# A change to a kernel

A Trainium2 kernel in Tile for eight cores. Each change is traced through the code before it is run; then its result is given, and at the end why.

## The inputs

From the reference program:

~~~python
kernel_name = 'mk_adaln_ffn_d1_seqx_r2_c54201'
_drawn_inputs = setup_float32
def setup_float32(seed: int=0):
    np.random.seed(seed)
    _w = jnp.asarray
    def _rec_inputs():
        import jax
        import jax.numpy as jnp
        _rk = jax.random.key(0)
        x = -0.000125 + 0.9999 * jax.random.normal(jax.random.fold_in(_rk, 1), (8, 512, 1024), jnp.float32)
        _lenS = 512 - jax.random.randint(jax.random.fold_in(_rk, 7), (8,), 0, max(1, 512 // 4) + 1, jnp.int32)
        _lenS2 = 512 - jax.random.randint(jax.random.fold_in(_rk, 8), (8,), 0, max(1, 512 // 4) + 1, jnp.int32)
        cond_2048 = 0.000782532 + 0.100527 * jax.random.normal(jax.random.fold_in(_rk, 11), (8, 1024), jnp.float32)
        return (x, cond_2048)
    x, cond_2048 = _rec_inputs()
    def _L0_cond_setup():
        import jax, jax.numpy as jnp
        import numpy as np
        key = jax.random.key(0)
        k1, k2, k3 = jax.random.split(key, 3)
        B, L, D, K = (4, 2048, 1024, 4)
        x = jax.random.normal(k1, (B, L, D), dtype=jnp.float32)
        w = jax.random.normal(k2, (K, 1, D), dtype=jnp.float32) * 0.1
        b = jax.random.normal(k3, (D,), dtype=jnp.float32) * 0.1
        return {'x': x, 'w': w, 'b': b}
    _L0_cond_all = _L0_cond_setup()
    _L0_cond_in = {k: v for k, v in _L0_cond_all.items() if k in ('b',)}
    del _L0_cond_all
    def _L0_ffn_setup():
        import jax, jax.numpy as jnp
        import numpy as np
        B, S, H, E = (2, 2048, 1024, 8)
        key = jax.random.key(0)
        k1, k2, k3 = jax.random.split(key, 3)
        x = jax.random.normal(k1, (B, S, H), dtype=jnp.float32)
        w_router = jax.random.normal(k2, (E, H), dtype=jnp.float32) * (1.0 / np.sqrt(H))
        w_experts = jax.random.normal(k3, (E, H, H), dtype=jnp.float32) * (1.0 / np.sqrt(H))
        return {'x': x, 'w_router': w_router, 'w_experts': w_experts}
    _L0_ffn_all = _L0_ffn_setup()
    _L0_ffn_in = {k: v for k, v in _L0_ffn_all.items() if k in ('w_router', 'w_experts')}
    del _L0_ffn_all
    return {'x': x, 'cond_2048': cond_2048, 'L0_cond_b': _L0_cond_in['b'], 'L0_ffn_w_router': _L0_ffn_in['w_router'], 'L0_ffn_w_experts': _L0_ffn_in['w_experts']}
def setup_float32(seed=0):
    import zlib
    import numpy as np
    out = dict(_drawn_inputs(seed))
    spreads = {}
    factors = {}
    for name, (base, spread) in spreads.items():
        noise = np.random.default_rng([zlib.crc32(name.encode()), seed]).standard_normal(out[name].shape)
        drawn = base * np.exp(spread * noise) if base else spread * noise
        out[name] = jnp.asarray(drawn.astype(out[name].dtype))
    for name, factor in factors.items():
        out[name] = (out[name] * factor).astype(out[name].dtype)
    return out
def setup_inputs():
    return {k: jnp.asarray(v).astype(jnp.bfloat16) for k, v in setup_float32(0).items()}
~~~

## The kernel

This version passes the check below. Parts that the changes do not touch are left out, as marked.

~~~python
from concourse import mybir
import concourse.bass as bass
import numpy as np
import ml_dtypes
from concourse.libnrt import PhysicalAddress, logical_to_physical_core_id
from concourse.kernels.custom_comms.operand import get_peer_info
bf = mybir.dt.bfloat16
f32 = mybir.dt.float32
i32 = mybir.dt.int32
ALU = mybir.AluOpType
AX = mybir.AxisListType
ALL = [list(range(8))]
NQ, S = 2, 3
ROW = 1026
# ... lines 15 to 20 left out
    return i.peer_pid, i.peer_routing_id, i.peer_dma_mask
def kernel(tc, ins, outs):
    nc = tc.nc
    x = ins["x"][:].flatten_outer_dims()
    w = ins["cond_2048"][:]
    b = ins["L0_cond_b"][:]
    wr = ins["L0_ffn_w_router"][:]
    W = ins["L0_ffn_w_experts"][:].flatten_outer_dims()
    out = outs[0][:].flatten_outer_dims()
    V, A, T, G = nc.vector, nc.scalar, nc.tensor, nc.gpsimd
    bfc = np.zeros((128, 640), dtype=ml_dtypes.bfloat16)
    bfc[:, 0:128] = np.eye(128)
    bfc[:, 128:256] = 1.0
    bfc[:, 256:384] = np.triu(np.ones((128, 128)), 1) - 1.0
    bfc[:, 384:512] = np.arange(128)[None, :]
    bfc[:, 512:576] = np.tile(np.eye(64), (2, 1))
    for j in range(2):
        o = 576 + 16 * j
        for pr in range(4):
            bfc[2 * pr + 1 - j, o + pr] = 1.0
        for e in range(8):
            bfc[8 + e, o + 4 + e] = 1.0
        if j == 0:
            bfc[16, o + 12] = 1.0
    bfc_d = nc.inline_tensor(bfc)
    fc = np.zeros((128, 336), dtype=np.float32)
    fc[:, 0:8] = 8 - np.arange(8)
    fc[:, 8:16] = 1.0
    fc[:, 16:24] = 0.0
    fc[:, 24:32] = np.arange(8)
    fc[:, 32:40] = 128.0 * S
    fc[:, 32] = 128.0 * (S - 1)
    fc[:, 40:48] = 128.0
    fc[:, 40] = 0.0
    fc[:, 48:48 + S] = 128.0 * np.arange(S)
    fc[:, 48] = -1.0
    fc[:, 52:52 + S] = 128.0 * (np.arange(S) - 1)
    fc[:, 56] = np.arange(128) + 1
    fc[:, 57:65] = np.arange(8)
    fc[:, 65] = 7 * S
    fc[:, 66:73] = np.arange(7) * S + 2
    for r in range(8):
        for q in range(NQ):
            for ch in range(2):
                o = 80 + 32 * ch + 2 * (r * NQ + q)
                fc[:, o] = 128.0 * (r * 4 + ch * NQ + q)
                fc[:, o + 1] = 128.0 * (r * NQ + q)
    fc[:, 144:272] = 1.0
    fc[:, 144:272:16] = 0.0
    fc[:, 272:304] = 1.0
    fc_d = nc.inline_tensor(fc)
    pc = np.zeros((8, 16), dtype=np.float32)
    pc[:, 0:8] = np.eye(8)
    pc[:, 8:8 + S] = (8 - np.arange(8))[:, None] * 8192.0 + 128.0 * np.arange(S)[None, :]
    pc_d = nc.inline_tensor(pc)
    pid = nc.partition_id()
    pidg = G.partition_id()
    ET = mybir.EngineType
    from contextlib import ExitStack
    def some(gen, n):
        for _ in range(n):
            if next(gen, "end") == "end":
                return
            yield
    def run(*gens):
        gens = list(gens)
        while gens:
            for g in list(gens):
                if next(g, "end") == "end":
                    gens.remove(g)
    with ExitStack() as es:
        pool = es.enter_context(tc.sbuf_pool(name="sb", bufs=1))
        rot = es.enter_context(tc.sbuf_pool(name="rot", bufs=2))
        rg = es.enter_context(tc.sbuf_pool(name="rg", bufs=3))
        pp = es.enter_context(tc.psum_pool(name="ps", bufs=2))
        pt = es.enter_context(tc.psum_pool(name="pt", bufs=2))
        pl = es.enter_context(tc.psum_pool(name="pl", bufs=1))
# ... lines 98 to 111 stand in the diff
        for a in range(4):
            nc.sync.dma_start(out=xs[a][0][:], in_=x[bass.ds(pid * 512 + a * 128, 128), :])
            if a == 0:
                nc.sync.dma_start(out=xs[a][1][1:128, :], in_=x[bass.ds(pid * 512, 127), :])
            else:
                nc.sync.dma_start(out=xs[a][1][:], in_=x[bass.ds(pid * 512 + a * 128 - 1, 128), :])
        act0 = front.tile([128, 1], bf, name="act0")
        A.copy(act0[:], warm[:, 0:1])
        cf = pool.tile([128, 336], f32, name="cf")
        nc.scalar.dma_start(out=cf[:], in_=fc_d[:])
        desc, caps, wmask, sid, sid0, pcol = cf[:, 0:8], cf[:, 32:40], cf[:, 40:48], cf[:, 48:48 + S], cf[:, 52:52 + S], cf[:, 56:57]
        nidx, lsrc, smask, sones = cf[:, 57:65], cf[:, 65:73], cf[:, 144:272], cf[:, 272:304]
        cp = pool.tile([128, 16], f32, name="cp")
# ... lines 125 to 135 stand in the diff
        pw = pl.tile([128, 16, 16], f32, name="pm")
        for hg in range(16):
            for j in range(2):
                T.matmul(pw[64 * j:64 * j + 64, hg, 0:13], lhsT=wb[:, hg * 64:(hg + 1) * 64], rhs=cb[0:17, 576 + 16 * j:576 + 16 * j + 13],
                         start=True, stop=True)
        w2f = front.tile([128, 16, 13], f32, name="w2f")
# ... lines 142 to 158 stand in the diff
                for h in range(8):
                    for j in range(2):
# ... lines 161 to 172 stand in the diff
        def const_logits():
            pc_ = pl.tile([128, 8], f32, name="pm")
            for hg in range(16):
                T.matmul(pc_[:], lhsT=w2b[:, hg, 12:13].to_broadcast([128, 128]), rhs=w2b[:, hg, 4:12], start=(hg == 0), stop=(hg == 15))
            V.tensor_copy(cst[:], pc_[:])
# ... lines 178 to 184 stand in the diff
            mx = pool.tile([128, NQ], f32, name="mx%d" % ch)
            V.tensor_reduce(mx[:], ls[:], axis=AX.X, op=ALU.max)
            yield
            eq = pool.tile([128, NQ, 8], f32, name="eq%d" % ch)
            V.tensor_tensor(eq[:], ls[:], mx[:].unsqueeze(2).to_broadcast([128, NQ, 8]), op=ALU.is_equal)
            yield
            V.tensor_tensor(eq[:], eq[:], desc.unsqueeze(1).to_broadcast([128, NQ, 8]), op=ALU.mult)
            yield
            et = pool.tile([128, NQ], f32, name="et%d" % ch)
            V.tensor_reduce(et[:], eq[:], axis=AX.X, op=ALU.max)
            ets[ch] = et
            yield
        def send_e(ch):
            cc.remote_dma_broadcast_einops(E[ch][:], ets[ch][:], remote_sem=cc.sems[ch], repeat="R p f -> S p R f")
            cc.wait_inc(cc.sems[ch], 16, acquire=[E[ch][:]])
        def conv(a):
            py = pp.tile([128, 2, 512], f32, name="mm")
            pe = pl.tile([128, 4, 80], f32, name="lg")
            for hg in range(16):
                o = pe[:, hg - 12, :] if hg >= 12 else py[:, hg // 6, (hg % 6) * 80:(hg % 6) * 80 + 80]
# ... lines 205 to 213 stand in the diff
            py, pe = pv
            y = xs[a][1]
            V.tensor_tensor(y[:, 768:1024].rearrange("p (g c) -> p g c", c=64), pe[:, :, 0:64], bb[:, 768:1024].rearrange("p (g c) -> p g c", c=64), op=ALU.add)
            V.tensor_tensor(y[:, 0:768].rearrange("p (b g c) -> p b g c", b=2, c=64), py[:, :, :, 0:64],
                            bb[:, 0:768].rearrange("p (b g c) -> p b g c", b=2, c=64), op=ALU.add)
            return y
        def send_y(a, y):
            cc.remote_dma_broadcast_einops(y_all[a // NQ][:, a % NQ], y[:], remote_sem=cc.sems[2 + a], repeat="R p f -> S R p f")
        def wait_y(a):
            cc.wait_inc(cc.sems[2 + a], 16, acquire=[y_all[a // NQ][:, a % NQ]])
        J = 8 * NQ
        carry = pool.tile([128, 4], f32, name="carry")
        V.memset(carry[:, 0:2], -1.0)
        V.memset(carry[:, 2:3], 1.0)
        V.memset(carry[:, 3:4], 0.0)
        class Meta:
            def __init__(self, ch):
                self.ch, self.c = ch, 0
                self.OHR = pool.tile([128, J, 128], bf, name="OHR")
            def sm(self, n, dt=f32):
                self.c += 1
                return pool.tile([128] + (n if isinstance(n, list) else [n]), dt, name="m%d_%d" % (self.ch, self.c))
            def counts(self):
                sm = self.sm
                self.Ej = E[self.ch][:].rearrange("p r a -> p (r a)")
                self.OH = OH = sm([8, J], bf)
                V.tensor_tensor(OH[:], self.Ej.unsqueeze(1).to_broadcast([128, 8, J]), desc.unsqueeze(2).to_broadcast([128, 8, J]), op=ALU.is_equal)
                OHf = OH[:].rearrange("p e j -> p (e j)")
                self.pm = pm = pl.tile([128, 2, 8 * J], f32, name="pm")
                T.matmul(pm[:, 0], lhsT=ones, rhs=OHf, start=True, stop=True)
                T.matmul(pm[:, 1], lhsT=ltri, rhs=OHf, start=True, stop=True)
                self.inc = sm([8, J])
                V.tensor_tensor_scan(self.inc[:].rearrange("p e j -> p (e j)"), smask, pm[:, 0], 0.0, op0=ALU.mult, op1=ALU.add)
            def ranks(self):
                sm, OH = self.sm, self.OH
                rk = sm([8, J])
                rkf = rk[:].rearrange("p e j -> p (e j)")
                V.tensor_tensor(rkf, self.inc[:].rearrange("p e j -> p (e j)"), self.pm[:, 1], op=ALU.add)
                yield
                V.tensor_tensor(rkf, rkf, OH[:].rearrange("p e j -> p (e j)"), op=ALU.mult)
                yield
                rkt = sm(J, i32)
                V.tensor_reduce(rkt[:], rk[:].rearrange("p e j -> p j e"), axis=AX.X, op=ALU.max)
                yield
                ri, ki = sm(J, i32), sm(J, i32)
                V.tensor_scalar(out=ri[:], in0=rkt[:], scalar1=127, scalar2=None, op0=ALU.bitwise_and)
                V.tensor_scalar(out=ki[:], in0=rkt[:], scalar1=-128, scalar2=None, op0=ALU.bitwise_and)
                yield
                rb = sm(J, bf)
                V.tensor_copy(rb[:], ri[:])
                Kt = sm(J)
                V.scalar_tensor_tensor(Kt[:], in0=self.Ej, scalar=8192.0, in1=ki[:], op0=ALU.mult, op1=ALU.add)
                self.Kt = Kt
                yield
                OHR = self.OHR
                h = J // 2
                V.tensor_tensor(OHR[:, 0:h], rb[:, 0:h].unsqueeze(2).to_broadcast([128, h, 128]), iota.unsqueeze(1).to_broadcast([128, h, 128]), op=ALU.is_equal)
                self.match(0, 1, cp[:, 8:9])
                yield
                V.tensor_tensor(OHR[:, h:J], rb[:, h:J].unsqueeze(2).to_broadcast([128, h, 128]), iota.unsqueeze(1).to_broadcast([128, h, 128]), op=ALU.is_equal)
                yield
                self.invert(0, 1)
                yield
            def match(self, s0, s1, key):
                n = s1 - s0
                sm = self.sm
                Mt = sm([J, n])
                V.tensor_tensor(Mt[:], self.Kt[:].unsqueeze(2).to_broadcast([128, J, n]), key.unsqueeze(1).to_broadcast([128, J, n]), op=ALU.is_equal)
                R = sm([J, 2, n], bf)
                P = sm([J, n], bf)
                V.tensor_scalar(out=P[:], in0=Mt[:], scalar1=pcol, scalar2=None, op0=ALU.mult)
                o = 80 + 32 * self.ch
                V.tensor_tensor(R[:], Mt[:].unsqueeze(2).to_broadcast([128, J, 2, n]), cf[:, o:o + 2 * J].rearrange("p (j k) -> p j k", k=2).unsqueeze(3).to_broadcast([128, J, 2, n]), op=ALU.mult)
                self.RP = (R, P)
            def invert(self, s0, s1):
                n = s1 - s0
                R, P = self.RP
                inv = pl.tile([128, 2, n], f32, name="pm")
                invf = inv[:].rearrange("p k s -> p (k s)")
                for j in range(J):
                    T.matmul(invf, lhsT=self.OHR[:, j, :], rhs=R[:, j].rearrange("p k s -> p (k s)"), start=(j == 0), stop=False)
                    T.matmul(inv[:], lhsT=self.OHR[:, j, :], rhs=P[:, j].unsqueeze(1).to_broadcast([128, 2, n]), start=False, stop=(j == J - 1))
                gi = self.sm([2, n], i32)
                V.tensor_scalar(out=gi[:], in0=inv[:], scalar1=-1.0, scalar2=0.0, op0=ALU.add, op1=ALU.max)
                si = self.sm(n, i32)
                em = self.sm(n)
# ... lines 300 to 306 stand in the diff
                sm = self.sm
                self.gi = {}
                m = sm(8, i32)
                V.tensor_scalar(out=m[:], in0=self.inc[:, :, J - 1], scalar1=127.0, scalar2=None, op0=ALU.add)
                yield
                Tn = sm(8, i32)
                V.tensor_scalar(out=Tn[:], in0=m[:], scalar1=-128, scalar2=None, op0=ALU.bitwise_and)
                yield
                fx = sm([S + 1, 8])
                own = fx[:, S, :]
                V.tensor_tensor(own, Tn[:], caps, op=ALU.min)
                yield
                ov = sm(8)
                V.tensor_tensor(ov[:], Tn[:], own, op=ALU.subtract)
                fs = sm([S, 8])
                V.tensor_tensor(fs[:], sid.unsqueeze(2).to_broadcast([128, S, 8]), own.unsqueeze(1).to_broadcast([128, S, 8]), op=ALU.is_ge)
                yield
                oo = sm([2, 8])
                V.tensor_tensor_scan(oo[:, 1], sones[:, 0:8], ov[:], 0.0, op0=ALU.mult, op1=ALU.add)
                fw = sm([S, 8])
                V.tensor_tensor(fw[:], fs[:], wmask.unsqueeze(1).to_broadcast([128, S, 8]), op=ALU.mult)
                yield
                V.tensor_tensor(oo[:, 0], oo[:, 1], ov[:], op=ALU.subtract)
                fi = sm([S, 8])
                V.tensor_tensor_scan(fi[:].rearrange("p s d -> p (s d)"), sones[:, 0:8 * S], fw[:].rearrange("p s d -> p (s d)"), 0.0, op0=ALU.mult, op1=ALU.add)
                yield
                v3 = sm([3, 8])
                V.tensor_copy(v3[:], cf[:, 8:32].rearrange("p (k e) -> p k e", k=3))
                V.tensor_tensor(fx[:, 0:S, :], fi[:], fw[:], op=ALU.subtract)
                V.scalar_tensor_tensor(v3[:, 1], in0=desc, scalar=8192.0, in1=oo[:, 0], op0=ALU.mult, op1=ALU.subtract)
                fl = sm(1)
                V.tensor_tensor(fl[:], fi[:, S - 2, 7:8], fi[:, S - 1, 7:8], op=ALU.add)
                yield
                V.tensor_scalar(out=fx[:, S - 1, :], in0=fi[:, S - 1, :], scalar1=-1.0, scalar2=fl[:], op0=ALU.mult, op1=ALU.add)
                yield
                V.tensor_scalar(out=fx[:, 0:S, 0], in0=sid0, scalar1=fi[:, S - 1, 7:8], scalar2=None, op0=ALU.add)
                V.tensor_tensor(v3[:, 1], v3[:, 1], caps, op=ALU.add)
                yield
                self.fs, self.fx, self.ovt = fs, fx, oo[:, 1, 7:8]
                fm = sm([S + 1, 8])
                V.tensor_tensor(fm[:], fx[:], cp[:, 0:8].unsqueeze(1).to_broadcast([128, S + 1, 8]), op=ALU.mult)
                yield
                g = sm(S + 1)
                V.tensor_reduce(g[:], fm[:], axis=AX.X, op=ALU.add)
                yield
                fr = sm(S)
                V.tensor_scalar(out=fr[:], in0=sid, scalar1=g[:, S:S + 1], scalar2=None, op0=ALU.is_ge)
                M2 = sm([S, 2, 8])
                V.tensor_tensor(M2[:], g[:, 0:S].unsqueeze(2).unsqueeze(3).to_broadcast([128, S, 2, 8]), oo[:].unsqueeze(1).to_broadcast([128, S, 2, 8]), op=ALU.is_ge)
                yield
                M = sm([S, 8])
                V.tensor_tensor(M[:], M2[:, :, 0], M2[:, :, 1], op=ALU.subtract)
                ok = sm(S)
                V.tensor_tensor(ok[:], fr[:], cp[:, 8:8 + S], op=ALU.mult)
                yield
                V.tensor_tensor(M[:], M[:], fr[:].unsqueeze(2).to_broadcast([128, S, 8]), op=ALU.mult)
                V.tensor_tensor(ok[:], cp[:, 8:8 + S], ok[:], op=ALU.subtract)
                yield
                Q = sm([3, S, 8])
                V.tensor_tensor(Q[:], M[:].unsqueeze(1).to_broadcast([128, 3, S, 8]), v3[:].unsqueeze(2).to_broadcast([128, 3, S, 8]), op=ALU.mult)
                yield
                tri = sm([3, S])
                V.tensor_reduce(tri[:], Q[:], axis=AX.X, op=ALU.add)
                yield
                key = sm(S)
                V.tensor_tensor(key[:], g[:, 0:S], tri[:, 0], op=ALU.mult)
                V.tensor_tensor(ok[:], ok[:], tri[:, 1], op=ALU.add)
                yield
                V.tensor_tensor(key[:], key[:], ok[:], op=ALU.add)
                self.key, self.tri = key, tri
                yield
            def rows(self):
                self.match(1, S, self.key[:, 1:S])
                yield
                self.invert(1, S)
                yield
            def weights(self):
                sm, tri = self.sm, self.tri
                regs = sm(3 * S, i32)
                V.tensor_copy(regs[:, 2 * S:3 * S], tri[:, 2])
                self.regs = regs
                held, old = carry[:, 0:2], carry[:, 2:4]
                for s in range(1, S):
                    v, xe = tri[:, 0, s:s + 1], tri[:, 2, s:s + 1]
                    H = sm(2)
                    V.tensor_scalar(out=H[:], in0=held, scalar1=xe, scalar2=None, op0=ALU.is_equal)
                    d = sm(2)
                    V.tensor_scalar(out=d[:], in0=held, scalar1=xe, scalar2=None, op0=ALU.subtract)
                    yield
                    h = sm(1)
                    V.tensor_reduce(h[:], H[:], axis=AX.X, op=ALU.add)
                    yield
                    nh = sm(1)
                    V.tensor_scalar(out=nh[:], in0=h[:], scalar1=-1.0, scalar2=1.0, op0=ALU.mult, op1=ALU.add)
                    yield
                    V.scalar_tensor_tensor(H[:], in0=old, scalar=nh[:], in1=H[:], op0=ALU.mult, op1=ALU.add)
                    V.tensor_tensor(regs[:, S + s:S + s + 1], nh[:], v, op=ALU.mult)
                    yield
                    u = sm(2)
                    V.tensor_scalar(out=u[:], in0=H[:], scalar1=v, scalar2=None, op0=ALU.mult)
                    t = sm(2)
                    V.tensor_scalar(out=t[:], in0=H[:], scalar1=-1.0, scalar2=1.0, op0=ALU.mult, op1=ALU.add)
                    yield
                    V.tensor_tensor(d[:], d[:], u[:], op=ALU.mult)
                    V.tensor_tensor(t[:], t[:], old, op=ALU.subtract)
                    V.scalar_tensor_tensor(regs[:, s:s + 1], in0=u[:, 1:2], scalar=2.0, in1=u[:, 0:1], op0=ALU.mult, op1=ALU.add)
                    yield
                    V.tensor_tensor(held, held, d[:], op=ALU.subtract)
                    V.scalar_tensor_tensor(old, in0=t[:], scalar=v, in1=old, op0=ALU.mult, op1=ALU.add)
                    yield
            def listing(self):
                sm = self.sm
                f = sm(8)
                p8 = sm(8)
                V.tensor_copy(f[:], self.fs[:, S - 1, :])
                V.tensor_copy(p8[:], self.fx[:, S - 1, :])
                yield
                V.tensor_copy(f[:, 0:1], self.fs[:, S - 2, 0:1])
                V.tensor_copy(p8[:, 0:1], self.fx[:, S - 2, 0:1])
                yield
                v = sm(8)
                V.tensor_scalar(out=v[:], in0=p8[:], scalar1=self.ovt, scalar2=None, op0=ALU.is_ge)
                yield
                V.tensor_tensor(v[:], v[:], f[:], op=ALU.mult)
                yield
                V.tensor_scalar(out=v[:], in0=v[:], scalar1=-1.0, scalar2=1.0, op0=ALU.mult, op1=ALU.add)
                yield
                c = sm(8)
                V.tensor_tensor_scan(c[:], sones[:, 0:8], v[:], 0.0, op0=ALU.mult, op1=ALU.add)
                vs = sm(8)
                V.tensor_tensor(vs[:], v[:], lsrc, op=ALU.mult)
                yield
                q = sm([8, 8])
                V.tensor_tensor(p8[:], c[:], v[:], op=ALU.subtract)
                yield
                V.tensor_tensor(q[:], nidx.unsqueeze(2).to_broadcast([128, 8, 8]), p8[:].unsqueeze(1).to_broadcast([128, 8, 8]), op=ALU.is_equal)
                yield
                V.tensor_tensor(q[:], q[:], vs[:].unsqueeze(1).to_broadcast([128, 8, 8]), op=ALU.mult)
                yield
                l8 = sm(8)
                V.tensor_reduce(l8[:], q[:], axis=AX.X, op=ALU.add)
                yield
                li = sm(9, i32)
                V.tensor_copy(li[:, 0:8], l8[:])
                V.tensor_tensor(li[:, 8:9], c[:, 7:8], cp[:, 0:1], op=ALU.mult)
                self.li = li
                yield
            def load_regs(self):
# ... lines 455 to 462 stand in the diff
                G.indirect_dma_start(out=t[:], out_offset=None, in_=x, in_offset=bass.IndirectOffsetOnAxis(ap=m.gi[s][:, 0], axis=0))
                m.xg.append(t)
        def gather_y(m, ss):
            for s in ss:
                t = rg.tile([128, 1024], bf, name="yg")
                G.indirect_dma_start(out=t[:], out_offset=None, in_=y_all[m.ch][:].rearrange("r q p f -> (r q p) f"),
                                     in_offset=bass.IndirectOffsetOnAxis(ap=m.gi[s][:, 1], axis=0))
                m.yg.append(t)
        def fetch(m, s):
            e = nc.values_load(m.regs[0:1, 2 * S + s:2 * S + s + 1], engines=[ET.SP], min_val=0, max_val=7)
# ... lines 473 to 483 stand in the diff
                T.transpose(px[:, hk, :], m.yg[s][:, hk * 128:(hk + 1) * 128], ident)
            m.yT[s] = rot.tile([128, 8, 128], bf, name="yT")
            A.copy(m.yT[s][:], px[:])
        def slot_m(m, s):
            pm = m.pm_[s] = pp.tile([128, 1024], f32, name="mm")
            for f in range(2):
                fs = slice(f * 512, (f + 1) * 512)
                T.matmul(pm[:, fs], lhsT=ident, rhs=m.xg[s][:, fs], start=True, stop=False)
                for hk in range(8):
                    wt = WT[:, bass.ds(m.b[s], 1), hk, fs].rearrange("p a d -> p (a d)") if s else WT[:, 0, hk, fs]
                    T.matmul(pm[:, fs], lhsT=m.yT[s][:, hk, :], rhs=wt, start=False, stop=(hk == 7))
        def slot_e(m, s):
            rs = res[m.ch][:, s, :]
            for f in range(2):
                A.copy(rs[:, f * 512:(f + 1) * 512], m.pm_[s][:, f * 512:(f + 1) * 512])
        def send(cc, items, first):
            for arm in tc.SwitchCoreId([ET.Pool], n=128):
                r = arm.logical % 8
                base = arm.logical - r
                dst = _pa(base)
                if r == 0:
                    if first:
# ... lines 506 to 515 stand in the diff
                                      bounds_check=4095, oob_is_err=False)
            tc.add_to_no_dep_group("sc", ii.ins)
# ... lines 518 to 527 stand in the diff
                if n == 8:
# ... lines 529 to 565 stand in the diff
            run(rA)
            partial(2, p2)
            y2 = conv_e(2, p2)
# ... lines 569 to 617 stand in the diff
            run(mB.weights())
            mB.load_regs()
            slot_t(mA, 2)
            foreign(mA, 2)
            slot_m(mA, 2)
            slot_e(mA, 2)
# ... lines 624 to 648 stand in the diff
        scatter_list(mB)
~~~

## The check

Each version is built for the chip and then run in the instruction-level simulator with its race detector on. The run must end, and the outputs must be finite and agree with the reference within bounds. A version can fail by a data race, a semaphore race, a deadlock, NaN or inf, wrong values, a read of memory that it has not written, or a refusal by the build. The simulator fills memory that was never written with NaN and refuses most reads of bytes that still belong to an earlier tile. Tile gives a tile its slot at its first write; tiles of one tag take their slots in the order in which the code first writes them, while other ready work may be reordered; a deadlock over slots is found when the kernel is built.

## Change 1, to the kernel above

~~~diff
--- before.py
+++ after.py
@@ -98,14 +98,19 @@
         fes = es.enter_context(ExitStack())
         front = fes.enter_context(tc.sbuf_pool(name="front", bufs=1))
         es.enter_context(tc.manual_schedule(engines={ET.PE, ET.Activation, ET.DVE, ET.Pool, ET.SP}))
-        wb = front.tile([17, 1024], bf, name="wb")
+        WT = pool.tile([128, 3, 8, 1024], bf, name="WT")
+        wb = WT[0:17, 1, 0, :]
         cb = pool.tile([128, 640], bf, name="cb")
         nc.scalar.dma_start(out=wb[0:8, :], in_=w)
         nc.sync.dma_start(out=cb[:], in_=bfc_d[:])
         G.dma_start(out=wb[16:17, :], in_=b.unsqueeze(0))
         nc.scalar.dma_start(out=wb[8:16, :], in_=wr)
         ident, ones, ltri, iota, id64 = cb[:, 0:128], cb[:, 128:256], cb[:, 256:384], cb[:, 384:512], cb[:, 512:576]
-        xs = [[front.tile([128, 1024], bf, name="xs%d_%d" % (a, j)) for j in range(2)] for a in range(4)]
+        big = pool.tile([128, 7 * S + 1, 1024], bf, name="recv1")
+        flat = big[:].rearrange("p s f -> p (s f)")
+        xs = [[flat[:, 13408 + 1024 * (2 * a + j):13408 + 1024 * (2 * a + j + 1)] for j in range(2)] for a in range(4)]
+        x2 = flat[:, 0:8288].rearrange("p (h c) -> p h c", c=518)
+        G.memset(x2[:, :, 0:6], 0.0)
         warm = front.tile([128, 128], bf, name="warm")
         V.memset(warm[:], 0.0)
         V.memset(xs[0][1][0:1, :], 0.0)
@@ -125,11 +130,11 @@
         nc.scalar.dma_start(out=cp[:], in_=pc_d[bass.ds(pid, 1), :].to_broadcast([128, 16]))
         bb = front.tile([128, 1024], bf, name="bb")
         nc.scalar.dma_start(out=bb[:], in_=b.partition_broadcast(128))
-        Wn = pool.tile([128, 8, 1024], bf, name="Wn")
-        def load_w(eng, row, h):
-            eng.dma_start(out=Wn[:, 2 * h:2 * h + 2, :], in_=W[bass.ds(row * 1024 + h * 256, 256), :].rearrange("(a p) d -> p a d", p=128))
-        for h in range(2):
-            load_w(nc.sync, pid, h)
+        Wn = [pool.tile([128, 8, 1024], bf, name="Wn")] * 2
+        def load_w(eng, k, row, h):
+            eng.dma_start(out=Wn[k][:, 2 * h:2 * h + 2, :], in_=W[bass.ds(row * 1024 + h * 256, 256), :].rearrange("(a p) d -> p a d", p=128))
+        for h in range(4):
+            load_w(nc.sync, 0, pid, h)
         wm = pt.tile([128, 8, 128], bf, name="tp")
         for i in range(28):
             T.transpose(wm[:, 0, :], warm[:], warm[:])
@@ -142,17 +147,15 @@
         V.tensor_copy(w2f[:], pw[:, :, 0:13])
         w2b = front.tile([128, 16, 13], bf, name="w2b")
         V.tensor_copy(w2b[:], pw[:, :, 0:13])
-        D = front.tile([128, 16, 4, 80], bf, name="D")
-        Vf = front.tile([128, 16, 4, 8], f32, name="Vf")
-        G.tensor_tensor(Vf[:], w2f[:, :, 0:4].unsqueeze(3).to_broadcast([128, 16, 4, 8]),
+        D = flat[:, 8288:13408].rearrange("p (h k c) -> p h k c", k=4, c=80)
+        Vf = WT[:, 2, 0, :].bitcast(f32).rearrange("p (h k e) -> p h k e", k=4, e=8)
+        G.tensor_tensor(Vf, w2f[:, :, 0:4].unsqueeze(3).to_broadcast([128, 16, 4, 8]),
                         w2f[:, :, 4:12].unsqueeze(2).to_broadcast([128, 16, 4, 8]), op=ALU.mult)
-        G.tensor_copy(D[:, :, :, 64:72], Vf[:])
-        G.tensor_tensor(D[:, :, :, 72:80], Vf[:], D[:, :, :, 64:72], op=ALU.subtract)
+        G.tensor_copy(D[:, :, :, 64:72], Vf)
+        G.tensor_tensor(D[:, :, :, 72:80], Vf, D[:, :, :, 64:72], op=ALU.subtract)
         for q in range(4):
             (G if q == 3 else V).tensor_tensor(D[:, 4 * q:4 * q + 4, :, 0:64], id64.unsqueeze(1).unsqueeze(1).to_broadcast([128, 4, 4, 64]),
                                                w2b[:, 4 * q:4 * q + 4, 0:4].unsqueeze(3).to_broadcast([128, 4, 4, 64]), op=ALU.mult)
-        x2 = front.tile([128, 16, 518], bf, name="x2")
-        G.memset(x2[:, :, 0:6], 0.0)
         def put_x(a):
             for g in range(2):
                 px = pt.tile([128, 8, 128], bf, name="tp")
@@ -161,12 +164,11 @@
                         hg = g * 8 + h
                         T.transpose(px[64 * j:64 * j + 64, h, :], xs[a][j][:, hg * 64:(hg + 1) * 64], ident)
                 A.copy(x2[:, g * 8:g * 8 + 8, 6 + a * 128:6 + (a + 1) * 128], px[:])
-        WT = pool.tile([128, 3, 8, 1024], bf, name="WT")
-        def put_wt(buf, fks):
+        def put_wt(k, buf, fks):
             for fk in fks:
                 px = pt.tile([128, 8, 128], bf, name="tp")
                 for hk in range(8):
-                    T.transpose(px[:, hk, :], Wn[:, fk, hk * 128:(hk + 1) * 128], ident)
+                    T.transpose(px[:, hk, :], Wn[k][:, fk, hk * 128:(hk + 1) * 128], ident)
                 dst = WT[:, bass.ds(buf, 1), :, fk * 128:(fk + 1) * 128].rearrange("p a h f -> p (a h) f") if not isinstance(buf, int) else WT[:, buf, :, fk * 128:(fk + 1) * 128]
                 A.copy(dst, px[:])
         cst = pool.tile([128, 8], f32, name="cst")
@@ -178,7 +180,10 @@
         ets, parts = {}, [pool.tile([128, NQ, 3, 16], f32, name="parts%d" % ch) for ch in range(2)]
         def top(ch):
             ls = pool.tile([128, NQ, 8], f32, name="ls%d" % ch)
-            V.tensor_reduce(ls[:], parts[ch][:].rearrange("p q k (l e) -> p q e (k l)", l=2), axis=AX.X, op=ALU.add)
+            if ch == 0:
+                V.tensor_reduce(ls[:], lgs[:].rearrange("p q (l e) -> p q e l", l=2), axis=AX.X, op=ALU.add)
+            else:
+                V.tensor_reduce(ls[:], parts[1][:].rearrange("p q k (l e) -> p q e (k l)", l=2), axis=AX.X, op=ALU.add)
             yield
             V.tensor_tensor(ls[:], ls[:], cst[:].unsqueeze(1).to_broadcast([128, NQ, 8]), op=ALU.add)
             yield
@@ -205,9 +210,17 @@
                 for pr in range(4):
                     T.matmul(o, lhsT=x2[:, hg, a * 128 + 2 * pr:a * 128 + 2 * pr + 128], rhs=D[:, hg, pr, :], start=(pr == 0), stop=(pr == 3))
             return py[:, :, 0:480].rearrange("p b (g c) -> p b g c", c=80), pe
+        def logits(ch):
+            lg = pl.tile([128, NQ, 16], f32, name="lg")
+            for q in range(NQ):
+                for hg in range(16):
+                    for pr in range(4):
+                        o = (ch * NQ + q) * 128 + 2 * pr
+                        T.matmul(lg[:, q], lhsT=x2[:, hg, o:o + 128], rhs=D[:, hg, pr, 64:80], start=(hg == 0 and pr == 0), stop=(hg == 15 and pr == 3))
+            return lg
         def partial(a, pv):
             py, pe = pv
-            t = parts[a // NQ]
+            t = parts[1]
             V.tensor_reduce(t[:, a % NQ, 0:2, :], py[:, :, :, 64:80].rearrange("p b g k -> p b k g"), axis=AX.X, op=ALU.add)
             V.tensor_reduce(t[:, a % NQ, 2, :], pe[:, :, 64:80].rearrange("p g k -> p k g"), axis=AX.X, op=ALU.add)
         def conv_e(a, pv):
@@ -300,7 +313,7 @@
                 V.tensor_scalar(out=em[:], in0=inv[:, 0], scalar1=0.0, scalar2=8192.0, op0=ALU.is_equal, op1=ALU.mult)
                 V.scalar_tensor_tensor(si[:], in0=inv[:, 0], scalar=-1.0, in1=em[:], op0=ALU.add, op1=ALU.add)
                 for s in range(s0, s1):
-                    V.tensor_copy(res[self.ch][:, s, 1024:1026].bitcast(i32), si[:, s - s0:s - s0 + 1])
+                    V.tensor_copy(resi[self.ch][:, s:s + 1], si[:, s - s0:s - s0 + 1])
                     self.gi[s] = gi[:, :, s - s0:s - s0 + 1]
             gi, si = None, None
             def slots(self):
@@ -455,8 +468,10 @@
                 self.b = [None] + [nc.values_load(self.regs[0:1, s:s + 1], engines=[ET.PE, ET.Activation], min_val=0, max_val=2) for s in range(1, S)]
         E = [pool.tile([128, 8, NQ], f32, name="E%d" % ch) for ch in range(2)]
         y_all = [nc.dram_tensor("y_all%d" % ch, [8, NQ, 128, 1024], bf) for ch in range(2)]
-        recv = [pool.tile([128, 7 * S + 1, ROW], bf, name="recv0")]
-        res = [pool.tile([128, S, ROW], bf, name="res0")]
+        recv = [pool.tile([128, 7 * S + 1, 1024], bf, name="recv0"), big]
+        recvi = pool.tile([128, 2, 7 * S + 1], i32, name="recvi")
+        resi = [pool.tile([128, S], i32, name="resi%d" % ch) for ch in range(2)]
+        res = [pool.tile([128, S, 1024], bf, name="res%d" % ch) for ch in range(2)]
         def gather_x(m, ss):
             for s in ss:
                 t = rg.tile([128, 1024], bf, name="xg")
@@ -473,11 +488,11 @@
             n = nc.values_load(m.regs[0:1, S + s:S + s + 1], engines=[ET.SP], min_val=0, max_val=1)
             with tc.If(n == 1):
                 for h in range(4):
-                    load_w(nc.sync, e, h)
+                    load_w(nc.sync, s % 2, e, h)
         def foreign(m, s):
             n = nc.values_load(m.regs[0:1, S + s:S + s + 1], engines=[ET.PE, ET.Activation], min_val=0, max_val=1)
             with tc.If(n == 1):
-                put_wt(m.b[s], range(8))
+                put_wt(s % 2, m.b[s], range(8))
         def slot_t(m, s):
             px = pt.tile([128, 8, 128], bf, name="tp")
             for hk in range(8):
@@ -506,10 +521,15 @@
                         cc.wait_entry_barrier(synchronizes=[])
                     tot = sum(bin(_peer(_pa(base + q), dst)[2]).count("1") for q in range(1, 8))
                     for ch, s, sem in items:
-                        cc.wait_inc(sem, tot, acquire=[recv[ch][:, s:7 * S:S, :]])
+                        acq = [recv[ch][:, s:7 * S:S, :]]
+                        if s == 0:
+                            acq.append(recvi[:, ch, 0:7 * S])
+                        cc.wait_inc(sem, tot * len(acq), acquire=acq)
                     continue
                 pnc, rid, mask = _peer(arm.pa, dst)
                 for ch, s, sem in items:
+                    if s == 0:
+                        cc.remote_dma(recvi[:, ch, (r - 1) * S:r * S], resi[ch][:], remote_sem=sem, pid=pnc, routing_id=rid, dma_engine_mask=mask)
                     cc.remote_dma(recv[ch][:, (r - 1) * S + s, :], res[ch][:, s, :], remote_sem=sem, pid=pnc, routing_id=rid, dma_engine_mask=mask)
         def put(src, idx):
             ii = G.indirect_dma_start(out=out, out_offset=bass.IndirectOffsetOnAxis(ap=idx, axis=0), in_=src, in_offset=None,
@@ -518,10 +538,15 @@
             tc.declare_no_dep(ii.ins, group="sc", reason="disjoint rows")
         def scatter(ch, s, rs):
             for r in rs:
-                src = recv[ch][:, (r - 1) * S + s, :] if r < 8 else res[ch][:, s, :]
-                put(src[:, 0:1024], src[:, 1024:1026].bitcast(i32))
+                k = (r - 1) * S + s
+                if r < 8:
+                    put(recv[ch][:, k, :], recvi[:, ch, k:k + 1])
+                else:
+                    put(res[ch][:, s, :], resi[ch][:, s:s + 1])
+        def keep(m):
+            V.tensor_copy(recv[m.ch][:, 7 * S, :], res[m.ch][:, 1, :])
+            V.tensor_copy(recvi[:, m.ch, 7 * S:7 * S + 1], resi[m.ch][:, 1:2])
         def scatter_list(m):
-            flat = recv[m.ch]
             lidx = pool.tile([128, 8], i32, name="lidx%d" % m.ch)
             cnt = nc.values_load(m.li[0:1, 8:9], engines=[ET.Pool, ET.Activation], min_val=0, max_val=8)
             def go(n):
@@ -529,37 +554,34 @@
                     return
                 with tc.If(cnt > n):
                     k = nc.values_load(m.li[0:1, n:n + 1], engines=[ET.Pool, ET.Activation], min_val=0, max_val=7 * S)
-                    src = flat[:, bass.ds(k, 1), :].rearrange("p a f -> p (a f)")
-                    st = rg.tile([128, 1024], bf, name="xg")
-                    A.copy(st[:], src[:, 0:1024])
-                    G.tensor_copy(lidx[:, n:n + 1], src[:, 1024:1026].bitcast(i32))
+                    st = rg.tile([128, 1024], bf, name="st")
+                    A.copy(st[:], recv[m.ch][:, bass.ds(k, 1), :].rearrange("p a f -> p (a f)"))
+                    G.tensor_copy(lidx[:, n:n + 1], recvi[:, m.ch, bass.ds(k, 1)])
                     put(st[:], lidx[:, n:n + 1])
                     go(n + 1)
             go(0)
-        with tc.collective(replica_groups=ALL, shared_outs=[E[0][:], E[1][:], y_all[0][:], y_all[1][:]], sems=6) as cc:
+        with tc.collective(replica_groups=ALL, shared_outs=[E[0][:], E[1][:], y_all[0][:], y_all[1][:], recv[0][:], recv[1][:], recvi[:]], sems=12) as cc:
             put_x(0)
             const_logits()
             put_x(1)
+            lgs = logits(0)
+            run(top(0))
+            send_e(0)
             p0 = conv(0)
-            partial(0, p0)
             y0 = conv_e(0, p0)
             send_y(0, y0)
             p1 = conv(1)
-            partial(1, p1)
-            run(top(0))
-            send_e(0)
             y1 = conv_e(1, p1)
             send_y(1, y1)
             put_x(2)
             put_x(3)
-            for h in range(2, 4):
-                load_w(nc.scalar, pid, h)
             mA, mB = Meta(0), Meta(1)
             for m in (mA, mB):
                 m.xg, m.yg, m.yT, m.pm_ = [], [], {}, {}
+            put_wt(0, 0, [0])
+            mA.counts()
             p2 = conv(2)
-            mA.counts()
-            put_wt(0, [0, 1])
+            put_wt(0, 0, [1, 2, 3])
             sA, sB = mA.slots(), mB.slots()
             rA = mA.ranks()
             run(some(rA, 8), some(sA, 10))
@@ -569,49 +591,46 @@
             p3 = conv(3)
             partial(3, p3)
             y3 = conv_e(3, p3)
-            put_wt(0, [2, 3])
             gather_x(mA, [0])
             wait_y(0)
             wait_y(1)
             gather_y(mA, [0])
+            send_y(2, y2)
             run(sA, top(1))
-            put_wt(0, [4, 5])
+            put_wt(0, 0, [4, 5])
             run(mA.rows())
             send_e(1)
-            send_y(2, y2)
             gather_x(mA, [1])
             gather_y(mA, [1])
             send_y(3, y3)
             gather_x(mA, [2])
             gather_y(mA, [2])
-            put_wt(0, [6, 7])
             slot_t(mA, 0)
+            put_wt(0, 0, [6, 7])
             slot_m(mA, 0)
             slot_e(mA, 0)
             run(mA.weights())
             mA.load_regs()
             fetch(mA, 1)
+            send(cc, [(0, 0, cc.sems[6])], True)
+            with tc.If(pidg == 0):
+                scatter(0, 0, range(1, 9))
             slot_t(mA, 1)
-            wait_y(2)
-            wait_y(3)
-        fes.close()
-        late = es.enter_context(tc.sbuf_pool(name="late", bufs=1))
-        recv.append(late.tile([128, 7 * S + 1, ROW], bf, name="recv1"))
-        res.append(late.tile([128, S, ROW], bf, name="res1"))
-        with tc.collective(replica_groups=ALL, shared_outs=[recv[0][:], recv[1][:]], sems=6) as cc:
             mB.counts()
             run(mB.ranks(), some(sB, 10))
             foreign(mA, 1)
             fetch(mA, 2)
             slot_m(mA, 1)
             slot_e(mA, 1)
+            wait_y(2)
+            wait_y(3)
             gather_x(mB, [0])
             gather_y(mB, [0])
-            send(cc, [(0, 0, cc.sems[0])], True)
-            with tc.If(pidg == 0):
-                scatter(0, 0, range(1, 9))
             run(sB)
             run(mB.rows())
+            send(cc, [(0, 1, cc.sems[7])], False)
+            with tc.If(pidg == 0):
+                scatter(0, 1, range(1, 8))
             slot_t(mB, 0)
             slot_m(mB, 0)
             slot_e(mB, 0)
@@ -624,25 +643,23 @@
             fetch(mB, 1)
             gather_x(mB, [1, 2])
             gather_y(mB, [1, 2])
-            send(cc, [(0, 1, cc.sems[1]), (1, 0, cc.sems[3])], False)
+            keep(mA)
+            run(mA.listing(), mB.listing())
+            send(cc, [(1, 0, cc.sems[9]), (0, 2, cc.sems[8])], False)
             with tc.If(pidg == 0):
-                scatter(0, 1, range(1, 8))
+                scatter(1, 0, range(1, 8))
+            scatter_list(mA)
             slot_t(mB, 1)
             foreign(mB, 1)
             fetch(mB, 2)
             slot_m(mB, 1)
             slot_e(mB, 1)
-            V.tensor_copy(recv[0][:, 7 * S, :], res[0][:, 1, :])
-            V.tensor_copy(recv[1][:, 7 * S, :], res[1][:, 1, :])
-            run(mA.listing(), mB.listing())
+            keep(mB)
             slot_t(mB, 2)
             foreign(mB, 2)
             slot_m(mB, 2)
             slot_e(mB, 2)
-            send(cc, [(0, 2, cc.sems[2]), (1, 1, cc.sems[4]), (1, 2, cc.sems[5])], False)
-        with tc.If(pidg == 0):
-            scatter(1, 0, range(1, 8))
-        scatter_list(mA)
+            send(cc, [(1, 1, cc.sems[10]), (1, 2, cc.sems[11])], False)
         with tc.If(pidg == 0):
             scatter(1, 1, range(1, 8))
             scatter(1, 0, [8])
~~~

### Trace

1. Hunks in order.
- Front: `wb` becomes `WT[0:17, 1, 0, :]`. `big` [128, 22, 1024] holds `x2`, `D` and `xs`.
- `Wn` becomes one tile listed twice, and all four `load_w` quarters go on SP.
- `Vf` becomes a bitcast of `WT[:, 2, 0, :]`. `put_wt` gains a buffer index.
- `top(0)` reads PSUM `lgs`. `logits` uses tag `lg`. `partial` writes `parts[1]` only.
- Row indices move to `resi` and `recvi`. `recv[1]` is `big`.
- `send` adds an index DMA at s == 0. `scatter`, `keep` and `scatter_list` follow, with the new tag `st`.
- One collective with 12 semaphores replaces two. `fes.close()`, the second collective and the `late` pool go.
- Sends, waits, listing and scatters are reordered.

2. Layout of `big`, in bf16 elements of 22528. `x2` is 16*518 = 8288, so 0 to 8288. `D` is 16*4*80 = 5120, so 8288 to 13408. `xs` is eight times 1024, ending at 21600. None overlap. `Vf` needs 16*4*8 = 512 f32, exactly one 1024-element bf16 row. The byte starts 16576 and 26816 are multiples of 4. `wb` and `Vf` sit in WT buffers 1 and 2, first rewritten by `foreign`, far behind the `pw` matmuls and the GpSimd reads; local dependencies cover that.

3. Space, with each tile padded to 32 bytes.
- Pool: WT 49152, big 45056, recv0 45056, Wn 16384, res 12288, OHR 4096, cf 1344, cb 1280, parts 768, top's tiles 384, recvi 192, E 128, cp, resi and lidx 64 each, cst and carry 32 each. Sum 176320 + 64 = 176384.
- Front: bb 2048, w2f 832, w2b 416, warm 256, act0 32, sum 3584. `rot` 4096. `rg` has xg, yg and st at 6144 each, 18432.
- Each Meta: counts and ranks 1568, first match and invert 256, slots 1600, rows 416, weights 448, listing 512, sum 4800; two give 9600.
- Total 212096. The Trainium skill gives 224 KiB less 16 KiB of descriptor scratch, about 208 KiB. It fits by about 700 bytes on the visible tiles.

4. PSUM: `mm` 2*2 banks, `tp` 2*1, `pm` 1, `lg` 1, sum 8. In `logits`, does the q = 1 start spoil q = 0? The q = 0 group has stopped at hg 15, pr 3 before q = 1 begins, so cleared bits do no harm. The last read is x2 column 134+128 = 262 exclusive, and `put_x(1)` fills to 6+256 = 262. `lgs` carries the hi and lo parts as `(l e)`, summed over l: the same value as the former three-part sum. `lg` is then taken by `conv(0)` after `run(top(0))` has read it.

5. Semaphores. E uses 0 and 1, y uses 2 to 5, sends use 6 to 11; each is used by one wait. At s == 0 each peer issues two DMAs on one semaphore, and the wait is `tot * len(acq)` = 2*tot. Only the full count releases, so mixed arrival is harmless. `resi` has all three columns by then: `mA.rows()` precedes the first send and `run(mB.rows())` precedes (1, 0).

6. Deadlock? Core 0 blocks on Pool for sems[6] after issuing its send_e(1), send_y(2) and send_y(3); peers need its send_e(0), send_y(0) and send_y(1), issued before those, to reach their first send. The later waits for y2 and y3 were fed earlier. `xg` fourth write (mB, 0) needs the slot of mA 0, freed by `slot_m(mA, 0)` earlier in order. mB 1 and 2 come behind `slot_m(mA, 2)`.

7. Lists. `scatter_list(mA)` follows `keep(mA)`, both listings and the waits for (0, 0), (0, 1) and (0, 2). k is at most 21 of 22 columns in `recvi`. `scatter_list(mB)` is last, behind `keep(mB)`. Their values are in place.

8. New sharing: `big` on core 0 is both local scratch and the target of peers' `remote_dma(recv[1]...)`. What holds a peer back? Formerly `recv1` lived in a later pool inside a second collective with its own entry barrier. Now the single collective is entered before `put_x(0)`, so its entry says nothing of later local use. Only data sent later, by core 0 or by peers that had its data, can order it here.

9. PE reads of `x2`, `D` and `xs[.][0]`: y3 is produced after `conv(3)`, matmuls finish in order, and a peer sends (1, 0) only after `wait_y(3)`. Closed for these reads.

10. The sources of the broadcasts remain. y0 is `xs[0][1]`, 14432 to 15456. Row 15 (peer 6, s = 0) begins at 15360 and overlaps. Each peer runs `wait_y(0)` and `wait_y(1)` before its own `send_y(3)`, so peer 6, having y3 from all, knows everybody received y0 and y1. That pair is ordered.

11. y2 is `xs[2][1]`, 18528 to 19552. Row 18 (peer 7, s = 0) is 18432 to 19456: an overlap of 928 elements. Peer 7's `wait_y(2)` proves that core 0's copy reached peer 7. Does it prove the copies to peers 1 to 6 have finished reading? Peers run their `wait_y(2)` after `send_y(3)` and send nothing to peer 7 afterwards; every later message goes to core 0. Nothing in core 0's printed code sends a release after the broadcast completes. The Trainium skill says that nothing orders DMAs across the 16 engines.

12. y3, 20576 to 21600, meets row 20 (peer 7, s = 2) in the same way. Core 0's own `wait_inc` acquire orders only core 0's later accesses, not the remote writer. `keep(mB)` writes row 21 locally over the end of y3; that is a tracked local hazard.

13. Weighing. Space, values, counts and order of waits hold. The remote write of (1, 0) from core 7 into row 18 of `recv[1]` has no chain from the remaining reads of y2 by core 0's broadcast. In time the two lie far apart, so values should be right, and a detector that follows source reads less strictly would let it pass. The forecast is a data race on `big`, with a pass nearly as likely.

Verdict before the run: it fails with a data race (chance of passing: 46 in 100).

### Result

The version failed with a data race.

~~~text
concourse.bass_interp.WorkerRaceCondition: Worker process crashed during simulation: 1 (exit code 1)
Worker 1 raised bass_rust.RaceCondition: Multi-core race on recv1_135: prior op issued by core 0, current op issued by core 7 (detected on core 0)
WRITE(recv1_135) without proper synchronization with prior op READ(recv1_135) that updates DMAHOSTGEN2_88 to 32, but this WRITE only waited on DMAHOSTGEN2_88 >= 16. The prior op reads the source of core 0's remote-DMA group 6: 8 of 8 directions arrived; core 0 semaphore 106: arrival value 16, this WRITE is ordered after 0; core 1 semaphore 106: arrival value 16, this WRITE is ordered after 0; core 3 semaphore 106: arrival value 16, this WRITE is ordered after 0; core 4 semaphore 106: arrival value 16, this WRITE is ordered after 0; core 2 semaphore 106: arrival value 16, this WRITE is ordered  [cut]
Prior Instruction I-1089 :  PL RemoteDMABroadcastHostgenTriggerAnt wait:S[DMAHOSTGEN0_88]>=32 out=[dt.bfloat16@y_all1_set+131072:[[1, 1], [1, 1966080]]] in=[dt.bfloat16@recv1_135_set+20576:[[22528, 128], [1, 1024]]] contiguous_bytes=2048 remote_sem=106 remote_sem_name=collective_5_88 local_sem_update=SyncUpdate(sync_type='semaphore', id=135, ant_name='DMAHOSTGEN2_88', update_mode='sem-add-imm', update_value=16, update_reg=None) src_stride_d=0 src_stride_i=262144 src_stride_j=0 dst_stride_s=524288 dst_stride_i=2048 dst_stride_j=0 dim_i=128 dim_j=1 dst_shared=False cce=0 cce_dtype=0 replica_grou [cut]
[cut]
~~~

## Trying a fix

Step 12 found it: `[22528, 128]` at offset 20576 is y3 in `xs[3][1]`, written by core 7 without DMAHOSTGEN2_88 at 32. The repair keeps this source out of remotely written rows; row 21, from 21504, has only the tracked local writer `keep`.

~~~diff
--- before.py
+++ after.py
@@ -109,5 +109,5 @@
         big = pool.tile([128, 7 * S + 1, 1024], bf, name="recv1")
         flat = big[:].rearrange("p s f -> p (s f)")
-        xs = [[flat[:, 13408 + 1024 * (2 * a + j):13408 + 1024 * (2 * a + j + 1)] for j in range(2)] for a in range(4)]
+        xs = [[flat[:, o:o + 1024] for o in (13408 + 2048 * a, 14432 + 2048 * a if a < 3 else 21504)] for a in range(4)]
         x2 = flat[:, 0:8288].rearrange("p (h c) -> p h c", c=518)
         G.memset(x2[:, :, 0:6], 0.0)
~~~

The y3 source becomes 21504 to 22528, exactly row 21, so no peer writes it and no space is added. The y3 trigger's wait for DMAHOSTGEN0_88 at 32 probably means that y2 has finished, which orders y2 before any peer that has y3. The y0 and y1 reads are ordered by step 10. The remaining risk is that y2's overlap with rows 18 and 19 is reported next, or a late fault on core 0 that the stop hid. Chance of passing: 81 in 100.

The patched version passed the check.

The run confirms that y3 may lie in row 21 and that y2 over rows 18 and 19 raises no report; the patched version was not run on a chip. It cures the fault and gives up nothing of the change: the scratch left 928 elements of `big` unused before the patch too, then behind y3 and now in front of it. "only the tracked local writer `keep`" is false: the x load and `conv_e` write there too, both local. y2's place still leans on the order of two broadcasts, and row 21, the only row that no peer writes, is now taken by y3.

## Why change 1 failed

The rule, from the message: a remote write into the source of a broadcast must be ordered after that broadcast's read of the source. Here the read is complete when `DMAHOSTGEN2_88` reaches 32; core 7's write was ordered only after 16, and after none of the arrivals at the cores that the message lists. `wait_y(3)` on a peer covers only the copies that reached that peer, and no message tells it that core 0's source was read for the others. Before the change `recv1` lay in the `late` pool of a second collective. In the printed order core 7's last send comes well behind its own use of y3, but nothing shown measures how the two would fall on a chip.

The trace in hindsight. The forecast was right. Step 12 decided it, with the rule of step 11: a peer's wait for a broadcast proves, of that broadcast's copies, only its own. Step 13 ranked y2 and row 18 first; the message reports y3, although core 7 sends row 18 before row 20. The printed trigger of y3 waits for `DMAHOSTGEN0_88` to reach 32; if that count is y2's, as the order of the sends suggests, y3's arrival orders rows 18 and 19 after y2. The patched version leaves y2 there and passed, so two claims are false for y2: the "no chain" of step 13, and step 11's that nothing in core 0's code sends a release after the broadcast.

Step 10's ordering of y0 and y1 is supported too, since the patched version keeps both in place, but its reason is loose: `wait_y` executes nothing, and it is `gather_y(mA, [0])`, a Pool read of `y_all[0]` ahead of `send_y(3, y3)`, that waits for them. Loose, step 6: "core 0 blocks on Pool for sems[6]"; `wait_inc` executes nothing by default, and core 0's later uses of the acquired parts of `recv[0]` and `recvi` wait, the first being the `scatter(0, 0, ...)` behind that send. The roughly 700 spare bytes of step 3 rest on visible tiles; the build succeeded.

To carry over. When a local tile that feeds a broadcast is overlaid on a buffer peers write remotely, check that each writer is ordered after the broadcast has finished reading the tile for every core, through its completion count or its arrival at all of them, not merely after the writer's own copy arrived.
